# A change to a kernel

A Trainium2 kernel in raw Bass. Each change is traced through the code before it is run; then its result is given, and at the end why.

## The inputs

From the reference program:

~~~python
kernel_name = 'mk_xattn_ffn_d2_seqx_r8_496b78'
~~~

The reference program's inputs, by name, type and shape:

~~~text
x: float32 [64, 64, 256]
ctx_2048: float32 [64, 64, 256]
mask_BxS2_ik0: int32 [64, 64]
L0_xattn_W_q: float32 [64, 512]
L0_xattn_W_kv: float32 [64, 1024]
L0_xattn_W_out: float32 [512, 64]
L0_xattn_b_out: float32 [64]
L0_ffn_gate_w: float32 [16, 256]
L0_ffn_w1: float32 [16, 64, 256]
L0_ffn_w2: float32 [16, 256, 64]
L0_ffn_w3: float32 [16, 64, 256]
L0_ffn_ws_gate: float32 [256, 256]
L0_ffn_ws_up: float32 [256, 256]
L0_ffn_ws_down: float32 [256, 256]
L0_ffn_shared_gate_w: float32 [1, 256]
L1_xattn_Wq: float32 [256, 256]
L1_xattn_bq: float32 [256]
L1_xattn_Wk: float32 [256, 256]
L1_xattn_bk: float32 [256]
L1_xattn_Wv: float32 [256, 256]
L1_xattn_bv: float32 [256]
L1_xattn_Wo: float32 [256, 256]
L1_xattn_bo: float32 [256]
L1_xattn_ln_gamma: float32 [256]
L1_xattn_ln_beta: float32 [256]
L1_xattn_residual_scale: float32 []
L1_ffn_gate_w: float32 [32, 256]
L1_ffn_gate_b: float32 [32]
L1_ffn_w_gate: float32 [32, 256, 128]
L1_ffn_b_gate: float32 [32, 128]
L1_ffn_w_up: float32 [32, 256, 128]
L1_ffn_b_up: float32 [32, 128]
L1_ffn_w_down: float32 [32, 128, 256]
L1_ffn_b_down: float32 [32, 256]
~~~

## The kernel

This version passes the check below. Parts that the changes do not touch are left out, as marked.

~~~python
import concourse.bass as bass
from concourse import mybir
from contextlib import ExitStack
F32 = mybir.dt.float32
BF16 = mybir.dt.bfloat16
I32 = mybir.dt.int32
ALU = mybir.AluOpType
ACT = mybir.ActivationFunctionType
AX = mybir.AxisListType
P = 128
B, S, H = 64, 64, 256
T = B * S
NT = T // P
KT = H // P
EPS = 1e-5
A_HEADS = 8
A_DH = 64
A_N = H
LEAD = 2
class Phase:
# ... lines 21 to 28 left out
    def sbuf(self, name, shape, dt=F32):
        return self.ctx.enter_context(self.nc.sbuf_tensor(f"{self.name}_{name}", shape, dt))
    def psum(self, name, shape, dt=F32):
        return self.ctx.enter_context(self.nc.psum_tensor(f"{self.name}_{name}", shape, dt))
    def sem(self, name):
        semaphore = self.nc.alloc_semaphore(f"{self.name}_{name}")
        self.semaphores.append(semaphore)
        return semaphore
def setup_attention_weights(ph, block, nc, ins, sb):
# ... lines 38 to 41 left out
    ps = ph.psum("ps_fold", [P, 2, A_HEADS * S])
# ... lines 43 to 45 left out
    copied = ph.sem("copied")
    @block.sync
    def _(sp):
        for c in range(2):
            sp.dma_start(wq[:, :, c, :], ins["wq"]).then_inc(weights_in, 16)
            sp.dma_start(wv[:, :, c, :], ins["wv"]).then_inc(weights_in, 16)
            sp.dma_start(sb["b_out"][c * S:(c + 1) * S, :], ins["b_out"]).then_inc(weights_in, 16)
        sp.dma_start(wk[:, :, :], ins["wk"]).then_inc(weights_in, 16)
        sp.dma_start(wo[:, :, :], ins["wo"]).then_inc(weights_in, 16)
    @block.gpsimd
    def _(pool):
        pool.memset(sb["minus_half"][:, :], -0.5)
        pool.memset(sb["onesf"][:, :], 1.0)
        pool.memset(sb["ident"][:, :], 0.0).then_inc(zeroed, 1)
        pool.wait_ge(zeroed, 1)
        pool.affine_select(out=sb["ident"][:, :], in_=sb["ident"][:, :], compare_op=ALU.not_equal, fill=1.0,
                           base=0, pattern=[[-1, P]], channel_multiplier=1).then_inc(zeroed, 1)
    @block.tensor
    def _(pe):
        pe.wait_ge(weights_in, 16 * 8)
        for h in range(A_HEADS):
            nc.tensor.matmul(ps[:, 0, h * S:(h + 1) * S], wq[:, h, :, :].rearrange("d c s -> d (c s)"),
                             wk[:, h, :], start=True, stop=True)
        for h in range(A_HEADS):
            last = nc.tensor.matmul(ps[:, 1, h * S:(h + 1) * S], wv[:, h, :, :].rearrange("d c s -> d (c s)"),
                                    wo[:, h, :], start=True, stop=True)
# ... lines 72 to 353 stand in the diff
class Moe:
    def __init__(self, nc, name, experts, top, inner):
        self.name, self.E, self.K, self.I = name, experts, top, inner
        self.CAP = T + P
        self.NB = (T * top + experts * (P - 1)) // P + 1
        self.NB += -self.NB % 8
        self.spare = self.NB - T * top // P
# ... lines 361 to 364 left out
    def tables(self, ctx, nc):
        def sbt(name, shape, dt):
            return ctx.enter_context(nc.sbuf_tensor(self.name + name, shape, dt))
        E, K = self.E, self.K
        self.slots = sbt("_slots", [P, NT, K], F32)
# ... lines 370 to 379 left out
def zero_operands(ph, block, nc, sb, m0):
    zeroed = ph.sem("operands_zeroed")
    @block.vector
    def _(dve):
        nc.vector.memset(sb["bias1"][:, :, :], 0.0).then_inc(zeroed, 1)
        nc.vector.memset(sb["b_down"][:, :], 0.0).then_inc(zeroed, 1)
        nc.vector.memset(sb["term_ones"][:, :], 0.0).then_inc(zeroed, 1)
        nc.vector.memset(sb["w_down0"][m0.I:P, :, :], 0.0).then_inc(zeroed, 1)
        dve.wait_ge(zeroed, 4)
        nc.vector.memset(sb["term_ones"][0:TERMS, :], 1.0).then_inc(zeroed, 1)
        dve.wait_ge(zeroed, 5)
    return zeroed
def setup_constants(ph, block, nc, ins, sb, moes, zeroed):
    m0, m1 = moes
# ... lines 394 to 399 left out
    def _(pool):
# ... lines 401 to 407 left out
        nc.gpsimd.affine_select(out=sb["before"][:, :], in_=sb["before"][:, :], compare_op=ALU.is_gt, fill=0.0,
                                base=0, pattern=[[1, P]], channel_multiplier=-1).then_inc(made, 1)
        nc.gpsimd.affine_select(out=sb["upto"][:, :], in_=sb["upto"][:, :], compare_op=ALU.is_ge, fill=0.0,
                                base=0, pattern=[[1, P]], channel_multiplier=-1).then_inc(made, 1)
# ... lines 412 to 429 left out
    def _(sp):
        sp.dma_start(rest[:, 0, :], ins["bias_gu1"]).then_inc(bias_in, 16)
        sp.wait_ge(split, 2 * TERMS - 1)
        sp.wait_ge(zeroed, 2)
        sp.dma_start(sb["b_down"][0:m1.E, :], ins["b_down1"]).then_inc(spread, 16)
        for n in range(TERMS):
            sp.dma_start(sb["bias1"][n:n + 1, :, :], term[:, n, :]).then_inc(spread, 16)
        sp.wait_ge(spread, 16 * (TERMS + 1))
def block_tables(nc, sb, m):
    E, NB = m.E, m.NB
    with ExitStack() as ctx:
        ph = Phase(ctx, nc, f"{m.name}_tables")
# ... lines 442 to 449 left out
        ps = ph.psum("ps_tables", [P, 4, 512])
# ... lines 451 to 455 left out
        block = ctx.enter_context(nc.Block())
# ... lines 457 to 462 left out
            nc.tensor.matmul(ps[:, 2, 128:128 + E], blocks_wide[:, :], sb["before"][0:E, 0:E], start=True, stop=True)\
# ... lines 464 to 476 left out
        def _(act):
            act.activation(wexp[:, :, :], m.weights[:, :, :], ACT.Exp).then_inc(act_done, 1)
            pad(act, mybir.EngineType.Activation, 1)
# ... lines 480 to 513 left out
        def _(sp):
            pad(sp, mybir.EngineType.SP, 0)
            for s in padded:
                sp.wait_ge(s, 16 * (E // 2))
def experts(nc, sb, m, w_gu, w_down, bias, up_ones, activate):
    NB, I = m.NB, m.I
    BODY = 4
    NI = NB // (2 * BODY)
    with ExitStack() as ctx:
        ph = Phase(ctx, nc, f"{m.name}_experts")
# ... lines 524 to 531 left out
        ps_y = ph.psum("ps_y", [P, 2, 2, H])
        opened = ph.sem("opened")
        passed = ph.sem("passed")
        rows_loaded = [ph.sem(f"rows_loaded{n}") for n in range(BODY)]
        rows_stored = [ph.sem(f"rows_stored{n}") for n in range(2)]
        x_made, x_ready = ph.sem("x_made"), ph.sem("x_ready")
# ... lines 538 to 540 left out
        y_made, y_ready = ph.sem("y_made"), ph.sem("y_ready")
        act_sems = dict(gu_made=gu_made, clipped=clipped, function_ready=function_ready, steps=steps, a_ready=a_ready,
                        at_made=at_made)
        block = ctx.enter_context(nc.Block())
        LD = 4
        def done(eng, s, it, r):
            eng.wait_ge(s, it * BODY + (r + 1 + LD))
        def exists(it, r):
            return not isinstance(it, int) or 0 <= it * BODY + r < NB // 2
        def run(eng, step):
            for r in range(-2, BODY + 1):
                step(0, r)
            with eng.Fori(1, NI - 1) as it:
                for r in range(1, BODY + 1):
                    step(it, r)
            for r in range(1, BODY + 1):
                step(NI - 1, r)
# ... lines 558 to 616 left out
                        last = nc.tensor.transpose(ps_a[0:I, b * P:(b + 1) * P], work[:, r % 2, 3, b, :], sb["ident"][:, :])
# ... lines 618 to 684 left out
        I = work.shape[4]
# ... lines 686 to 690 left out
        I = work.shape[4]
# ... lines 692 to 696 left out
class ClippedSwish:
# ... lines 698 to 704 left out
    def product(nc, dve, done, it, q, ps_gu, work, s, body, between):
        I = work.shape[4]
# ... lines 707 to 721 left out
class Routing:
    def __init__(self, ctx, nc, sb, m, wg, bias):
        ph = Phase(ctx, nc, f"{m.name}_routing")
        E, K = m.E, m.K
        self.nc, self.sb, self.m, self.wg, self.bias = nc, sb, m, wg, bias
# ... lines 727 to 729 left out
        self.index = ph.sbuf("index", [P, GT, 8], mybir.dt.uint32)
# ... lines 731 to 737 left out
        self.ps = ph.psum("ps_logits", [P, 512])
# ... lines 739 to 748 left out
    STEPS = 9
    def step_done(self, dve, it, q, n):
        dve.wait_ge(self.steps, it * (2 * self.STEPS) + (self.STEPS * q + n))
# ... lines 752 to 758 left out
    def choose(self, dve, it, q, done):
        nc, m, K, E = self.nc, self.m, self.m.K, self.m.E
        done(dve, self.logits_made, it, q)
        ps = self.ps[:, 0:GT * self.W].rearrange("p (j e) -> p j e", j=GT)
# ... lines 763 to 773 left out
        dve.sem_inc(self.passed, 1)
# ... lines 775 to 777 left out
        nc.vector.tensor_tensor(m.weights[:, bass.ds((it * 2 + q) * GT, GT), :], self.top[:, :, 0:K],
                                self.top[:, :, 0:1].to_broadcast([P, GT, K]), ALU.subtract).then_inc(self.steps, 1)
# ... lines 780 to 795 left out
        nc, sb, m, E = self.nc, self.sb, self.m, self.m.E
# ... lines 797 to 799 left out
            nc.tensor.matmul(out, sb["before"][:, :], self.mask[:, j, :], start=True, stop=False)
# ... lines 801 to 804 left out
    def place_rows(self, dve, it, q, done):
        nc, m, K, E = self.nc, self.m, self.m.K, self.m.E
        done(dve, self.ranks_made, it, q)
        nc.vector.tensor_tensor(self.place[:, :, :], self.ps[:, 0:GT * E].rearrange("p (j e) -> p j e", j=GT),
                                m.region[:, :, :], ALU.add).then_inc(self.place_ready, 1)
# ... lines 810 to 821 left out
        nc.vector.tensor_reduce(self.slots_f[:, :], self.picked[:, :, :], AX.X, ALU.add).then_inc(self.steps, 1)
        self.step_done(dve, it, q, 9)
        nc.vector.tensor_copy(self.slots[:, q % 2, :], self.slots_f[:, :]).then_inc(self.slots_ready, 1)
        nc.vector.tensor_copy(m.slots[:, bass.ds((it * 2 + q) * GT, GT), :],
                              self.slots_f[:, :].rearrange("p (j k) -> p j k", j=GT))
    def scatter(self, pool, it, q, xn, tiles, done):
        K = self.m.K
        done(pool, self.slots_ready, it, q)
        pool.sem_inc(self.passed, 1)
        for j in tiles:
            for k in range(K):
                n = j * K + k
                pool.indirect_dma_start(self.m.rows_in, bass.IndirectOffsetOnAxis(ap=self.slots[:, q % 2, n:n + 1], axis=0),
                                        xn[:, j, :], None).then_inc(self.scattered[q % 2], 16)
    def mark_sent(self, pool, it, q):
        n = 16 * GT * self.m.K
        pool.wait_ge(self.scattered[q % 2], it * n + n * (q // 2 + 1))
        pool.sem_inc(self.rows_sent, 1)
    def start(self, pool, lead):
        for s in (self.logits_made, self.logits_ready, self.mask_ready, self.ranks_made, self.place_ready,
# ... lines 842 to 848 stand in the diff
        stats = ph.sbuf("stats", [P, GT, 6])
        mv = ph.sbuf("mean_var", [P, GT, 2])
        vare = ph.sbuf("var_eps", [P, GT])
        rstd = ph.sbuf("rstd", [P, GT])
        xn = ph.sbuf("xn", [P, 2, GT, H])
        xt = ph.sbuf("xt", [P, 2, KT, GN])
        silu = ph.sbuf("silu", [P, 2, GN])
        hidden = ph.sbuf("hidden", [P, 2, 2, GN])
        sg = ph.sbuf("sg", [P, GT])
        ps_x = ph.psum("ps_x", [P, KT, GN])
        ps_gu = ph.psum("ps_gu", [P, 2, 2, GN])
        ps_o = ph.psum("ps_o", [P, 2, H])
        rt = Routing(ctx, nc, sb, m, w["gate"], None)
        opened, passed = ph.sem("opened"), ph.sem("passed")
        rt.passed = passed
        norm_steps = ph.sem("norm_steps")
        rstd_ready, xn_ready = ph.sem("rstd_ready"), ph.sem("xn_ready")
# ... lines 866 to 868 left out
        h_ready = [ph.sem("h_ready0"), ph.sem("h_ready1")]
        sg_ready = ph.sem("sg_ready")
        o_made = [ph.sem("o_made0"), ph.sem("o_made1")]
        x_ready = [ph.sem("x_ready0"), ph.sem("x_ready1")]
        block = ctx.enter_context(nc.Block())
        def done(eng, s, it, q):
# ... lines 875 to 880 stand in the diff
            def transposes(it, q):
                done(pe, xn_ready, it, q)
                done(pe, xt_ready, it, q - 1)
                for j in range(GT):
                    for kt in range(KT):
                        last = nc.tensor.transpose(ps_x[:, kt, j * P:(j + 1) * P], xn[:, q % 2, j, kt * P:(kt + 1) * P],
                                                   sb["ident"][:, :])
                last.then_inc(xt_made, 1)
            def gate_up_half(it, q, f):
                done(pe, h_ready[f], it, q - 1)
                if f == 0:
                    done(pe, x_ready[1], it, q - 1)
                for u in range(2):
                    for kt in range(KT):
                        last = nc.tensor.matmul(ps_gu[:, f, u, :], w["shared_in"][:, u, kt, f * P:(f + 1) * P],
                                                xt[:, q % 2, kt, :], start=(kt == 0), stop=(kt == KT - 1))
                last.then_inc(gu_made[f], 1)
            def down(it, q, pair):
# ... lines 899 to 908 left out
                last.then_inc(o_made[pair], 1)
# ... lines 910 to 926 left out
        def _(act):
            act.wait_ge(opened, 1)
# ... lines 929 to 996 left out
            def step(it, q):
                if exists(it, q + 1):
                    norm_deviation(nc, pool, sb, it, q + 1, vare, rstd, norm_steps, xn_ready, rstd_ready, done)
                if exists(it, q) and not (isinstance(it, int) and it * 2 + q == 0):
                    rt.mark_sent(pool, it, q - 1)
                rt.scatter(pool, it, q, xn[:, q % 2, :, :], range(GT), done)
# ... lines 1003 to 1011 left out
def norm_statistics(nc, dve, x_sb, it, q, stats, mv, vare, norm_steps, passed):
    base = it * 6 + 3 * q
    for j in range(GT):
        last = nc.vector.bn_stats(stats[:, j, :], x_sb[:, bass.ds((it * 2 + q) * GT + j, 1), :].rearrange("p a n -> p (a n)"))
# ... lines 1016 to 1019 left out
        last = nc.vector.bn_aggr(mv[:, j, :], stats[:, j, :])
# ... lines 1021 to 1028 left out
def norm_apply(nc, dve, x_sb, it, q, mv, rstd, xn, rstd_ready, xn_ready, done, free):
    done(dve, rstd_ready, it, q)
    free()
    for j in range(GT):
        last = nc.vector.tensor_scalar(xn[:, j, :],
                                       x_sb[:, bass.ds((it * 2 + q) * GT + j, 1), :].rearrange("p a n -> p (a n)"),
                                       mv[:, j, 0:1], rstd[:, j:j + 1], ALU.subtract, ALU.mult)
    last.then_inc(xn_ready, 1)
# ... lines 1037 to 1046 left out
        base = it * 6 + 3 * q
# ... lines 1048 to 1064 left out
        ph = Phase(ctx, nc, "combine0")
# ... lines 1066 to 1070 left out
        opened, passed = ph.sem("opened"), ph.sem("passed")
        staged, steps, used = ph.sem("slots_staged"), ph.sem("sum_steps"), ph.sem("rows_used")
        gathered = [ph.sem(f"gathered{j}") for j in range(GT)]
        block = ctx.enter_context(nc.Block())
# ... lines 1075 to 1129 left out
        ph = Phase(ctx, nc, "attn1")
        x_sb, ident = sb["x"], sb["ident"]
# ... lines 1132 to 1148 left out
        rsum = ph.sbuf("rsum", [P, C_HALF, 2])
# ... lines 1150 to 1156 left out
        ps_s = ph.psum("ps_s", [P, KT, 512])
# ... lines 1158 to 1160 left out
        opened, passed = ph.sem("opened"), ph.sem("passed")
        rt.passed = passed
        loaded = [ph.sem("ct_loaded0"), ph.sem("ct_loaded1")]
# ... lines 1164 to 1178 left out
        BODY = 2 * GT
        block = ctx.enter_context(nc.Block())
# ... lines 1181 to 1196 left out
        def run(eng, step):
            for r in range(BODY):
                step(0, r)
            with eng.Fori(1, NG // 2 - 1) as it:
                for r in range(BODY):
                    step(it, r)
            for r in range(BODY + 2 * GT + 2):
                step(NG // 2 - 1, r)
        @block.sync
        def _(sp):
            def load(it, q):
                sp.dma_start(ct[:, q % 2, :, :], ins["ctx_t"][:, :, bass.ds((it * 2 + q) * GN, GN)]).then_inc(loaded[q % 2], 16)
# ... lines 1209 to 1230 left out
            def values(it, r, u):
                ct_loaded(it, r // GT)
                use_done(pe, bank_free, it, u - 1)
                for kt in range(KT):
                    last = nc.tensor.matmul(ps_q[:, 0:H], ct[:, (r // GT) % 2, kt, (r % GT) * P:(r % GT + 1) * P],
                                            w["v"][:, kt, :], start=(kt == 0), stop=(kt == KT - 1))
                last.then_inc(bank_made, 1)
            def project(it, q, f, u, weights, source):
                use_done(pe, bank_free, it, u - 1)
                for kt in range(KT):
                    last = nc.tensor.matmul(ps_q[:, :], weights[:, kt, f * P:(f + 1) * P], source[:, kt, :],
                                            start=(kt == 0), stop=(kt == KT - 1))
                last.then_inc(bank_made, 1)
            def queries(it, q, f, u):
                gdone(pe, xt_ready, it, q)
                project(it, q, f, u, w["q"], xt)
# ... lines 1247 to 1354 left out
            def copy_transposed(it, q, out, made, ready, reader):
                gdone(act, made, it, q)
                reader(it, q)
                last = nc.scalar.activation(out[:, :, :], ps_x[:, :, :], ACT.Copy)
                last.then_inc(ready, 1)
# ... lines 1360 to 1543 left out
def setup_attention1(ph, block, nc, ins, sb, w):
    mask_i = ph.sbuf("mask_i", [P, NT], I32)
    rs = ph.sbuf("rs_in", [P, 1])
    bv = ph.sbuf("bv_in", [P, KT])
# ... lines 1548 to 1550 left out
    loaded, steps, masked = ph.sem("weights_loaded"), ph.sem("scale_steps"), ph.sem("mask_steps")
# ... lines 1552 to 1584 left out
    def _(pe):
        pe.wait_ge(loaded, 16 * 14)
        pe.wait_ge(steps, 1)
        for kt in range(KT):
            last = nc.tensor.matmul(ps_b[:, 0:H], bv_wide[:, kt, :], w["o"][:, kt, :], start=(kt == 0), stop=(kt == KT - 1))
        last.then_inc(bias_made, 1)
    @block.gpsimd
    def _(pool):
# ... lines 1593 to 1599 left out
        nc.gpsimd.affine_select(out=head_mask[:, :], in_=head_mask[:, :], compare_op=ALU.is_gt, fill=0.0,
                                base=C_DH, pattern=[[C_DH, C_HALF]], channel_multiplier=-1).then_inc(made, 1)
        pool.wait_ge(made, 3)
def combine1(nc, sb, m, out):
    K, E = m.K, m.E
    with ExitStack() as ctx:
        ph = Phase(ctx, nc, "combine1")
# ... lines 1607 to 1613 left out
        ps_t = ph.psum("ps_t", [P, GT, P])
        ps_b = ph.psum("ps_b", [P, GT, 512])
        find = SlotFinder(ph, nc, m)
        opened, passed = ph.sem("opened"), ph.sem("passed")
# ... lines 1618 to 1622 left out
        block = ctx.enter_context(nc.Block())
# ... lines 1624 to 1644 left out
                        last = nc.tensor.transpose(ps_t[0:E, j, :], by_expert[:, j, :], sb["ident"][:, :])
# ... lines 1646 to 1653 left out
        def _(act):
            act.wait_ge(opened, 1)
            with act.Fori(0, NG // 2) as it:
                for q in range(2):
                    act.wait_ge(we_t_made, it * 2 + (q + 1))
                    nc.scalar.activation(by_expert_t[0:E, q, :, :], ps_t[0:E, :, :], ACT.Copy).then_inc(we_t_ready, 1)
        @block.vector
        def _(dve):
# ... lines 1662 to 1665 left out
            def stage(it, q):
# ... lines 1667 to 1671 left out
                nc.vector.tensor_tensor(weighted[:, :, :].rearrange("p (j k) e -> p j k e", j=GT),
                                        find.onehot[:, :, :].rearrange("p (j k) e -> p j k e", j=GT),
                                        m.weights[:, bass.ds((it * 2 + q) * GT, GT), :].unsqueeze(3)
                                        .to_broadcast([P, GT, K, E]), ALU.mult).then_inc(weight_steps, 1)
# ... lines 1676 to 1678 left out
                nc.vector.tensor_reduce(by_expert[:, :, :], weighted[:, :, :].rearrange("p (j k) e -> p j e k", j=GT),
                                        AX.X, ALU.add).then_inc(weight_steps, 1)
            def tile(it, q, j):
# ... lines 1682 to 1687 left out
                base = it * (2 * GT * K) + (q * GT + j) * K
                nc.vector.tensor_tensor(acc[:, j, 1, :], x, ps_b[:, j, 0:H], ALU.add).then_inc(steps, 1)
                for k in range(K):
                    into = x if k == K - 1 else acc[:, j, k % 2, :]
                    dve.wait_ge(steps, base + (k + 1))
# ... lines 1693 to 1708 left out
            dve.wait_ge(used, NT + GT)
        @block.sync
        def _(sp):
            with sp.Fori(0, NT) as t:
                sp.wait_ge(used, t + (GT + 1))
                sp.sem_inc(passed, 1)
                sp.dma_start(out[bass.ds(t * P, P), :], sb["x"][:, bass.ds(t, 1), :].rearrange("p a n -> p (a n)"))\
                  .then_inc(stored, 16)
            sp.wait_ge(stored, 16 * NT)
def build_program(nc, ins, out):
    with ExitStack() as ctx:
        def sbt(name, shape, dt=F32):
            return ctx.enter_context(nc.sbuf_tensor(name, shape, dt))
        m0 = Moe(nc, "l0", experts=16, top=2, inner=64)
        m1 = Moe(nc, "l1", experts=32, top=4, inner=128)
        sb = dict(x=sbt("x_sb", [P, NT, H]), ident=sbt("ident", [P, P]), minus_half=sbt("minus_half", [P, 1]),
# ... lines 1725 to 1728 left out
                  b_out=sbt("b_out", [P, 1]))
# ... lines 1730 to 1735 left out
        w_down1 = sbt("w_down1", [P, m1.E, H])
        later_loaded = ctx.enter_context(nc.semaphore("later_loaded"))
        with ExitStack() as layer0:
            def sb0(name, shape, dt=F32):
                return layer0.enter_context(nc.sbuf_tensor(name, shape, dt))
            m0.tables(layer0, nc)
            w0 = dict(gate=sb0("w0_gate", [P, KT, m0.E + 1]), shared_in=sb0("w0_shared_in", [P, 2, KT, H]),
                      shared_out=sb0("w0_shared_out", [P, 2, H]))
            w_gu0 = sb0("w_gu0", [P, m0.E, KT, 2 * m0.I])
            w_down0 = sb0("w_down0", [P, m0.E, H])
# ... lines 1746 to 1756 stand in the diff
                    block = setup.enter_context(nc.Block())
                    zeroed = zero_operands(phases[0], block, nc, sb, m0)
                    setup_attention_weights(phases[0], block, nc, ins, sb)
                    setup_attention1(phases[1], block, nc, ins, sb, w1)
# ... lines 1761 to 1769 stand in the diff
        with nc.sbuf_tensor("w_gu1", [P, m1.E, KT, 2 * m1.I], F32) as w_gu1:
            half = m1.E // 2
# ... lines 1772 to 1778 stand in the diff
    with nc.Block() as block:
        @block.sync
        def _(sp):
            sp.wait_ge(semaphore, count)
def _heads(w):
    return w.reshape(64, 8, 64).transpose(2, 1, 0)
def _rows(w):
    return w.T.reshape(KT, P, -1).transpose(1, 0, 2)
def _layouts(a):
# ... lines 1788 to 1792 left out
    return {
        "x": a["x"].reshape(T, H), "ctx": a["ctx_2048"],
        "ctx_keys": a["ctx_2048"].reshape(NT, 2, S, KT, P).transpose(0, 4, 1, 3, 2),
# ... lines 1796 to 1814 left out
def kernel(**inputs):
# ... lines 1816 to 1819 left out
    arrays, ins = {}, {}
    for name, a in _layouts({n: np.asarray(a) for n, a in inputs.items()}).items():
        arrays["in_" + name] = np.ascontiguousarray(a)
        ins[name] = nc.dram_tensor("in_" + name, a.shape, mybir.dt.from_np(a.dtype), kind="ExternalInput").ap()
# ... lines 1824 to 1827 left out
~~~

## The check

Each version is built for the chip and then run in the instruction-level simulator with its race detector on. The run must end, and the outputs must be finite and agree with the reference within bounds. A version can fail by a data race, a semaphore race, a deadlock, NaN or inf, wrong values, a read of memory that it has not written, or a refusal by the build. The simulator fills memory that was never written with NaN and refuses most reads of bytes that still belong to an earlier tile.

## Change 1, to the kernel above

~~~diff
--- before.py
+++ after.py
@@ -72,282 +72,266 @@
         last.then_inc(folded, 1)
     @block.vector
     def _(dve):
-        nc.vector.memset(sb["a_bd"][:, :, :, :], 0.0).then_inc(copied, 1)
         dve.wait_ge(folded, 1)
-        dve.wait_ge(copied, 1)
-        for c in range(2):
-            half = slice(c * S, (c + 1) * S)
-            nc.vector.tensor_scalar(sb["a_bd"][half, c, :, :].rearrange("p g n -> p (g n)"), ps[half, 0, :],
-                                    float(A_DH) ** -0.5, None, ALU.mult).then_inc(copied, 1)
-            nc.vector.tensor_copy(sb["bv"][half, :, :],
-                                  ps[half, 1, :].rearrange("p (g c s) -> p g c s", c=2, s=S)[:, :, c, :]).then_inc(copied, 1)
-        dve.wait_ge(copied, 5)
+        nc.vector.tensor_scalar(sb["a_dup"][:, :], ps[:, 0, :], float(A_DH) ** -0.5, None, ALU.mult).then_inc(copied, 1)
+        nc.vector.tensor_copy(sb["b_dup"][:, :], ps[:, 1, :]).then_inc(copied, 1)
+        dve.wait_ge(copied, 2)
         dve.wait_ge(weights_in, 16 * 8)
-def attention0(nc, ins, sb, later=(), later_written=None):
-    STEPS = 8
-    TOTAL = NT * STEPS
-    BODY = 2 * STEPS
+def attention0(nc, ins, sb, scratch, later=(), later_written=None):
+    TILE = 4
+    TOTAL = NT * TILE
+    BODY = 2 * TILE
     with ExitStack() as ctx:
         ph = Phase(ctx, nc, "attn0")
-        x_sb, a_bd, bv, ctx_d, ident = sb["x"], sb["a_bd"], sb["bv"], sb["ctx_d"], sb["ident"]
+        x_sb, a_dup, b_dup, ctx_d, ident = sb["x"], sb["a_dup"], sb["b_dup"], sb["ctx_d"], sb["ident"]
         xn = ph.sbuf("xn", [P, 2, A_N])
         stats = ph.sbuf("stats", [P, 6])
         mv = ph.sbuf("mean_var", [P, 2])
         vare = ph.sbuf("var_eps", [P, 1])
         rstd = ph.sbuf("rstd", [P, 1])
-        q_sb = ph.sbuf("q_sb", [P, 2, A_N])
-        prob = ph.sbuf("prob", [P, 2, 4, A_N])
+        q_sb = ph.sbuf("q_sb", [P, 2, 2, A_N])
+        vb = ph.sbuf("vb", [P, 2, KT, 2, A_HEADS * S])
+        prob = scratch[:, 0:16, :].rearrange("p (s c) n -> p s c n", s=4)
+        prob_t = scratch[:, 16:32, :].rearrange("p (i b h k) n -> p i b h k n", i=2, b=2, h=2)
         negmax = ph.sbuf("negmax", [P, 2, 4])
         sums = ph.sbuf("sums", [P, 2, 4])
         rsum = ph.sbuf("rsum", [P, 2, 4])
-        prob_t = ph.sbuf("prob_t", [P, 2, 2, 2, A_N])
-        ctx_keys = ph.sbuf("ctx_keys", [P, 2, 2, 2, S])
-        y_sb = ph.sbuf("y_sb", [P, 4, A_N])
         ps_s = ph.psum("ps_s", [P, 2, 4, A_N])
-        ps_t = ph.psum("ps_t", [P, 2, 2, A_N])
-        ps_qo = ph.psum("ps_qo", [P, 2, A_N])
-        ps_y = ph.psum("ps_y", [P, 512])
+        ps_t = ph.psum("ps_t", [P, 2, KT, A_N])
+        ps_qo = ph.psum("ps_qo", [P, 2, 2 * A_N])
         loaded = [ph.sem("tile_loaded0"), ph.sem("tile_loaded1")]
         ln_steps = ph.sem("ln_steps")
         rstd_ready = ph.sem("rstd_ready")
         xn_ready = ph.sem("xn_ready")
         q_made, q_ready = ph.sem("q_made"), ph.sem("q_ready")
+        v_made, v_ready = ph.sem("v_made"), ph.sem("v_ready")
         s_made, max_ready, exp_ready = ph.sem("s_made"), ph.sem("max_ready"), ph.sem("exp_ready")
         rsum_ready, prob_ready = ph.sem("rsum_ready"), ph.sem("prob_ready")
         t_made, t_ready = ph.sem("t_made"), ph.sem("t_ready")
-        y_made, y_ready = ph.sem("y_made"), ph.sem("y_ready")
         o_made, x_ready = ph.sem("o_made"), ph.sem("x_ready")
-        opened = ph.sem("opened")
         passed = ph.sem("passed")
         block = ctx.enter_context(nc.Block())
-        def step_done(eng, s, it, r):
-            eng.wait_ge(s, it * BODY + (r + 1 + LEAD))
-        def two_done(eng, s, it, p):
-            eng.wait_ge(s, it * (BODY // 2) + (p + 1 + LEAD))
-        def tile_done(eng, s, it, q):
-            eng.wait_ge(s, it * 2 + (q + 1 + LEAD))
-        def tile_loaded(eng, it, q):
-            eng.wait_ge(loaded[q % 2], it * 64 + 64 * (q // 2 + 1))
-        def exists(it, r):
-            return not isinstance(it, int) or 0 <= it * BODY + r < TOTAL
-        def run(eng, step):
-            for r in range(2):
-                step(0, r)
+        def done(eng, s, it, per, index):
+            if isinstance(it, int):
+                if it * per + index >= 0:
+                    eng.wait_ge(s, it * per + index + 1)
+            else:
+                eng.wait_ge(s, it * per + (index + 1))
+        def pair_done(eng, s, it, p):
+            done(eng, s, it, BODY, p)
+        def step_done(eng, s, it, n):
+            done(eng, s, it, 2 * BODY, n)
+        def tile_done(eng, s, it, t):
+            done(eng, s, it, 2, t)
+        def tile_loaded(eng, it, t):
+            eng.wait_ge(loaded[t % 2], it * 48 + 48 * (t // 2 + 1))
+        def exists(it, p):
+            return not isinstance(it, int) or 0 <= it * BODY + p < TOTAL
+        def run(eng, period):
+            for r in range(-4, 2):
+                period(0, r)
             with eng.Fori(0, NT // 2 - 1) as it:
                 for r in range(2, BODY + 2):
-                    step(it, r)
-            for r in range(2, BODY + 2):
-                step(NT // 2 - 1, r)
+                    period(it, r)
+            for r in range(2, BODY + 1):
+                period(NT // 2 - 1, r)
         @block.sync
         def _(sp):
-            sp.wait_ge(opened, 1)
-            def load(it, q):
-                tile = it * 2 + q
+            def load(it, t):
+                tile = it * 2 + t
                 for c in range(2):
-                    sp.dma_start(ctx_d[c * S:(c + 1) * S, q % 2, :, :],
+                    sp.dma_start(ctx_d[c * S:(c + 1) * S, t % 2, :, :],
                                  ins["ctx"][bass.ds(tile * 2, 2), :, :].rearrange("b s n -> s b n"))\
-                      .then_inc(loaded[q % 2], 16)
-                sp.dma_start(ctx_keys[:, q % 2, :, :, :],
-                             ins["ctx_keys"][bass.ds(tile, 1), :, :, :, :].rearrange("a p b k s -> (a p) b k s"))\
-                  .then_inc(loaded[q % 2], 16)
+                      .then_inc(loaded[t % 2], 16)
                 sp.dma_start(x_sb[:, bass.ds(tile, 1), :].rearrange("p a n -> p (a n)"),
-                             ins["x"][bass.ds(tile * P, P), :]).then_inc(loaded[q % 2], 16)
+                             ins["x"][bass.ds(tile * P, P), :]).then_inc(loaded[t % 2], 16)
             load(0, 0)
             load(0, 1)
             for into, source in later:
                 sp.dma_start(into, source).then_inc(later_written, 16)
             with sp.Fori(0, NT // 2 - 1) as it:
-                for q in range(2):
-                    step_done(sp, s_made, it, q * STEPS + STEPS - 1)
+                for t in range(2):
+                    step_done(sp, s_made, it, 2 * TILE * t + 2 * TILE - 1)
                     sp.sem_inc(passed, 1)
-                    step_done(sp, y_made, it, q * STEPS + STEPS - 1)
-                    sp.sem_inc(passed, 1)
-                    tile_done(sp, xn_ready, it, q)
-                    sp.sem_inc(passed, 1)
-                    load(it, q + 2)
+                    load(it, t + 2)
         @block.tensor
         def _(pe):
-            pe.wait_ge(opened, 1)
-            def queries(it, r):
-                tile_done(pe, xn_ready, it, r // STEPS)
-                step_done(pe, q_ready, it, r - 1)
-                if exists(it, r - 7):
-                    two_done(pe, x_ready, it, (r - 7) // 2)
-                nc.tensor.matmul(ps_qo[:, 0, :], a_bd[:, r % 2, r % STEPS // 2, :], xn[:, (r // STEPS) % 2, :],
-                                 start=True, stop=True).then_inc(q_made, 1)
-            def scores(it, r):
-                tile_loaded(pe, it, r // STEPS)
-                step_done(pe, q_ready, it, r)
-                step_done(pe, exp_ready, it, r - 2)
+            def queries(it, p):
+                tile_done(pe, xn_ready, it, p // TILE)
+                pair_done(pe, v_ready, it, p)
+                pair_done(pe, x_ready, it, p - 4)
+                for b in range(2):
+                    half = slice(b * S, (b + 1) * S)
+                    last = nc.tensor.matmul(ps_qo[:, b, A_N:2 * A_N], a_dup[half, p % TILE * P:(p % TILE + 1) * P],
+                                            xn[half, p // TILE % 2, :], start=True, stop=True)
+                last.then_inc(q_made, 1)
+            def values(it, v):
+                t, c = v // TILE, v % TILE
+                kt, part = c % KT, c // KT
+                tile_loaded(pe, it, t)
+                pair_done(pe, q_ready, it, v - 1)
+                for b in range(2):
+                    half = slice(b * S, (b + 1) * S)
+                    last = nc.tensor.matmul(ps_qo[:, b, A_N:2 * A_N], ctx_d[half, t % 2, b, kt * P:(kt + 1) * P],
+                                            b_dup[half, part * A_N:(part + 1) * A_N], start=True, stop=True)
+                last.then_inc(v_made, 1)
+            def scores(it, n):
+                p, b = n // 2, n % 2
+                pair_done(pe, q_ready, it, p)
+                step_done(pe, exp_ready, it, n - 2)
                 for qt in range(2):
                     for h in range(2):
                         half = slice(h * S, (h + 1) * S)
-                        last = nc.tensor.matmul(ps_s[:, r % 2, 2 * h + qt, :], q_sb[half, r % 2, qt * P:(qt + 1) * P],
-                                                ctx_d[half, (r // STEPS) % 2, r % 2, :], start=True, stop=True)
+                        last = nc.tensor.matmul(ps_s[:, b, 2 * h + qt, :], q_sb[half, p % 2, b, qt * P:(qt + 1) * P],
+                                                ctx_d[half, p // TILE % 2, b, :], start=True, stop=True)
                 last.then_inc(s_made, 1)
-            def project(it, r):
-                step_done(pe, y_ready, it, r)
-                if exists(it, r + 5):
-                    step_done(pe, q_ready, it, r + 5)
-                for b in range(2):
-                    last = nc.tensor.matmul(ps_qo[b * S:(b + 1) * S, 1, :], bv[:, r % STEPS // 2, :],
-                                            y_sb[:, (r - 1 + b) % 4, :], start=True, stop=True)
-                last.then_inc(o_made, 1)
-            def transposes(it, r):
-                step_done(pe, prob_ready, it, r)
-                step_done(pe, t_ready, it, r - 1)
+            def transposes(it, n):
+                step_done(pe, prob_ready, it, n)
+                step_done(pe, t_ready, it, n - 1)
                 for h in range(2):
-                    for kt in range(2):
+                    for kt in range(KT):
                         for qt in range(2):
                             last = nc.tensor.transpose(ps_t[:, h, kt, qt * P:(qt + 1) * P],
-                                                       prob[:, r % 2, 2 * h + qt, kt * P:(kt + 1) * P], ident[:, :])
+                                                       prob[:, n % 4, 2 * h + qt, kt * P:(kt + 1) * P], ident[:, :])
                 last.then_inc(t_made, 1)
-            def context_sums(it, r):
-                step_done(pe, t_ready, it, r)
-                step_done(pe, y_ready, it, r - 1)
-                for kt in range(2):
-                    for h in range(2):
-                        last = nc.tensor.matmul(ps_y[h * S:(h + 1) * S, 0:A_N], ctx_keys[:, (r // STEPS) % 2, r % 2, kt, :],
-                                                prob_t[:, r % 2, h, kt, :], start=(kt == 0), stop=(kt == 1))
-                last.then_inc(y_made, 1)
-            def step(it, r):
+            def outputs(it, p):
+                step_done(pe, t_ready, it, 2 * p + 1)
+                if exists(it, p + 4):
+                    pair_done(pe, v_ready, it, p + 4)
+                for h in range(2):
+                    head = p % TILE * 2 + h
+                    for kt in range(KT):
+                        for b in range(2):
+                            last = nc.tensor.matmul(ps_qo[b * S:(b + 1) * S, 0, 0:A_N],
+                                                    vb[:, p // TILE % 2, kt, b, head * S:(head + 1) * S],
+                                                    prob_t[:, p % 2, b, h, kt, :],
+                                                    start=(h == 0 and kt == 0), stop=(h == 1 and kt == KT - 1))
+                last.then_inc(o_made, 1)
+            def period(it, r):
+                if exists(it, r + 2):
+                    queries(it, r + 2)
+                if exists(it, r + 1):
+                    scores(it, 2 * r + 2)
                 if exists(it, r + 3):
-                    queries(it, r + 3)
-                if exists(it, r + 2):
-                    scores(it, r + 2)
-                if r % 2 == 1 and exists(it, r - 2):
-                    project(it, r - 2)
+                    values(it, r + 3)
+                if exists(it, r + 1):
+                    scores(it, 2 * r + 3)
                 if exists(it, r):
-                    transposes(it, r)
+                    transposes(it, 2 * r)
                 if exists(it, r - 1):
-                    context_sums(it, r - 1)
-            queries(0, 0)
-            queries(0, 1)
-            scores(0, 0)
-            queries(0, 2)
-            scores(0, 1)
-            run(pe, step)
+                    outputs(it, r - 1)
+                if exists(it, r):
+                    transposes(it, 2 * r + 1)
+            run(pe, period)
         @block.scalar
         def _(act):
-            act.wait_ge(opened, 1)
-            def copy_queries(it, r):
-                step_done(act, q_made, it, r)
-                step_done(act, s_made, it, r - 2)
-                nc.scalar.activation(q_sb[:, r % 2, :], ps_qo[:, 0, :], ACT.Copy).then_inc(q_ready, 1)
-            def copy_sums(it, r):
-                step_done(act, y_made, it, r)
-                if exists(it, r - 4):
-                    two_done(act, o_made, it, (r - 4) // 2)
-                nc.scalar.activation(y_sb[:, r % 4, :], ps_y[:, 0:A_N], ACT.Copy).then_inc(y_ready, 1)
-            def exps(it, r):
-                step_done(act, max_ready, it, r)
-                step_done(act, t_made, it, r - 2)
-                step_done(act, rsum_ready, it, r - 2)
+            def copy_queries(it, p):
+                pair_done(act, q_made, it, p)
+                step_done(act, s_made, it, 2 * p - 3)
+                nc.scalar.activation(q_sb[:, p % 2, :, :], ps_qo[:, :, A_N:2 * A_N], ACT.Copy).then_inc(q_ready, 1)
+            def copy_values(it, v):
+                t, c = v // TILE, v % TILE
+                kt, part = c % KT, c // KT
+                pair_done(act, v_made, it, v)
+                pair_done(act, o_made, it, t * TILE - 5)
+                nc.scalar.activation(vb[:, t % 2, kt, :, part * A_N:(part + 1) * A_N], ps_qo[:, :, A_N:2 * A_N], ACT.Copy)\
+                    .then_inc(v_ready, 1)
+            def exps(it, n):
+                step_done(act, max_ready, it, n)
+                step_done(act, t_made, it, n - 4)
+                step_done(act, rsum_ready, it, n - 2)
                 for c in range(4):
-                    last = nc.scalar.activation(prob[:, r % 2, c, :], ps_s[:, r % 2, c, :], ACT.Exp,
-                                                bias=negmax[:, r % 2, c:c + 1], accum_out=sums[:, r % 2, c:c + 1])
+                    last = nc.scalar.activation(prob[:, n % 4, c, :], ps_s[:, n % 2, c, :], ACT.Exp,
+                                                bias=negmax[:, n % 2, c:c + 1], accum_out=sums[:, n % 2, c:c + 1])
                 last.then_inc(exp_ready, 1)
-            def step(it, r):
-                if exists(it, r - 2):
-                    copy_sums(it, r - 2)
+            def period(it, r):
+                if exists(it, r + 2):
+                    copy_queries(it, r + 2)
                 if exists(it, r + 3):
-                    copy_queries(it, r + 3)
-                if exists(it, r + 2):
-                    exps(it, r + 2)
-            copy_queries(0, 0)
-            copy_queries(0, 1)
-            exps(0, 0)
-            copy_queries(0, 2)
-            exps(0, 1)
-            run(act, step)
+                    copy_values(it, r + 3)
+                for b in range(2):
+                    if exists(it, r + 1):
+                        exps(it, 2 * r + 2 + b)
+            run(act, period)
         @block.vector
         def _(dve):
-            dve.wait_ge(opened, 1)
-            def norm_statistics(it, q):
-                tile = x_sb[:, bass.ds(it * 2 + q, 1), :].rearrange("p a n -> p (a n)")
-                base = it * 6 + 3 * q
-                tile_loaded(dve, it, q)
+            def norm_statistics(it, t):
+                tile = x_sb[:, bass.ds(it * 2 + t, 1), :].rearrange("p a n -> p (a n)")
+                base = it * 6 + 3 * t
+                tile_loaded(dve, it, t)
                 nc.vector.bn_stats(stats[:, :], tile).then_inc(ln_steps, 1)
                 dve.wait_ge(ln_steps, base + 1)
                 dve.sem_inc(passed, 1)
                 nc.vector.bn_aggr(mv[:, :], stats[:, :]).then_inc(ln_steps, 1)
                 dve.wait_ge(ln_steps, base + 2)
                 nc.vector.tensor_scalar(vare[:, :], mv[:, 1:2], EPS, None, ALU.add).then_inc(ln_steps, 1)
-            def norm_apply(it, q):
-                tile = x_sb[:, bass.ds(it * 2 + q, 1), :].rearrange("p a n -> p (a n)")
-                tile_done(dve, rstd_ready, it, q)
-                if not (isinstance(it, int) and it * 2 + q < 2):
-                    step_done(dve, q_made, it, (q - 2) * STEPS + STEPS - 1)
-                nc.vector.tensor_scalar(xn[:, q % 2, :], tile, mv[:, 0:1], rstd[:, 0:1],
+            def norm_apply(it, t):
+                tile = x_sb[:, bass.ds(it * 2 + t, 1), :].rearrange("p a n -> p (a n)")
+                tile_done(dve, rstd_ready, it, t)
+                pair_done(dve, q_made, it, t * TILE - 5)
+                nc.vector.tensor_scalar(xn[:, t % 2, :], tile, mv[:, 0:1], rstd[:, 0:1],
                                         ALU.subtract, ALU.mult).then_inc(xn_ready, 1)
-            def maxima(it, r):
-                step_done(dve, s_made, it, r)
-                step_done(dve, exp_ready, it, r - 2)
-                nc.vector.tensor_reduce(negmax[:, r % 2, :], ps_s[:, r % 2, :, :], AX.X, ALU.max,
+            def maxima(it, n):
+                step_done(dve, s_made, it, n)
+                nc.vector.tensor_reduce(negmax[:, n % 2, :], ps_s[:, n % 2, :, :], AX.X, ALU.max,
                                         negate=True).then_inc(max_ready, 1)
-            def reciprocals(it, r):
-                step_done(dve, exp_ready, it, r)
-                step_done(dve, prob_ready, it, r - 2)
-                nc.vector.reciprocal(rsum[:, r % 2, :], sums[:, r % 2, :]).then_inc(rsum_ready, 1)
-            def copy_transposed(it, r):
-                step_done(dve, t_made, it, r)
-                step_done(dve, y_made, it, r - 2)
-                nc.vector.tensor_copy(prob_t[:, r % 2, :, :, :], ps_t[:, :, :, :]).then_inc(t_ready, 1)
+            def reciprocals(it, n):
+                step_done(dve, exp_ready, it, n)
+                step_done(dve, prob_ready, it, n - 2)
+                nc.vector.reciprocal(rsum[:, n % 2, :], sums[:, n % 2, :]).then_inc(rsum_ready, 1)
+            def copy_transposed(it, n):
+                step_done(dve, t_made, it, n)
+                pair_done(dve, o_made, it, n // 2 - 2)
+                nc.vector.tensor_copy(prob_t[:, n // 2 % 2, n % 2, :, :, :], ps_t[:, :, :, :]).then_inc(t_ready, 1)
             def residual(it, p):
-                tile = x_sb[:, bass.ds(it * 2 + p // 4, 1), :].rearrange("p a n -> p (a n)")
-                two_done(dve, o_made, it, p)
-                two_done(dve, x_ready, it, p - 1)
-                if p % 4 == 3:
-                    nc.vector.scalar_tensor_tensor(out=tile, in0=ps_qo[:, 1, :], scalar=sb["b_out"][:, 0:1], in1=tile,
+                tile = x_sb[:, bass.ds(it * 2 + p // TILE, 1), :].rearrange("p a n -> p (a n)")
+                pair_done(dve, o_made, it, p)
+                pair_done(dve, x_ready, it, p - 1)
+                if p % TILE == TILE - 1:
+                    nc.vector.scalar_tensor_tensor(out=tile, in0=ps_qo[:, 0, 0:A_N], scalar=sb["b_out"][:, 0:1], in1=tile,
                                                    op0=ALU.add, op1=ALU.add).then_inc(x_ready, 1)
                 else:
-                    nc.vector.tensor_tensor(tile, ps_qo[:, 1, :], tile, ALU.add).then_inc(x_ready, 1)
-            def step(it, r):
-                if exists(it, r + 2):
-                    maxima(it, r + 2)
+                    nc.vector.tensor_tensor(tile, ps_qo[:, 0, 0:A_N], tile, ALU.add).then_inc(x_ready, 1)
+            def period(it, r):
+                for b in range(2):
+                    if exists(it, r + 1):
+                        maxima(it, 2 * r + 2 + b)
+                if exists(it, r):
+                    copy_transposed(it, 2 * r)
                 if exists(it, r + 1):
-                    reciprocals(it, r + 1)
-                if r % 2 == 1 and exists(it, r - 2):
-                    residual(it, (r - 3) // 2)
+                    reciprocals(it, 2 * r + 2)
+                if exists(it, r - 1):
+                    residual(it, r - 1)
                 if exists(it, r):
-                    copy_transposed(it, r)
-                if r % STEPS == 1 and exists(it, r + STEPS):
-                    norm_statistics(it, r // STEPS + 1)
-                if r % STEPS == 3 and exists(it, r + STEPS):
-                    norm_apply(it, r // STEPS + 1)
-            norm_statistics(0, 0)
-            norm_apply(0, 0)
-            maxima(0, 0)
-            maxima(0, 1)
-            reciprocals(0, 0)
-            run(dve, step)
-            two_done(dve, x_ready, NT // 2 - 1, BODY // 2 - 1)
+                    copy_transposed(it, 2 * r + 1)
+                if exists(it, r + 1):
+                    reciprocals(it, 2 * r + 3)
+                if r % TILE == 0 and exists(it, r + TILE):
+                    norm_statistics(it, r // TILE + 1)
+                if r % TILE == 1 and exists(it, r + TILE):
+                    norm_apply(it, r // TILE + 1)
+            run(dve, period)
+            pair_done(dve, x_ready, NT // 2 - 1, BODY - 1)
         @block.gpsimd
         def _(pool):
-            for s in (rstd_ready, xn_ready, q_made, q_ready, s_made, max_ready, exp_ready, rsum_ready, prob_ready,
-                      t_made, t_ready, o_made, y_made, y_ready, x_ready):
-                pool.sem_inc(s, LEAD)
-            pool.sem_inc(opened, 1)
-            def normalise(it, r):
-                step_done(pool, rsum_ready, it, r)
-                nc.gpsimd.tensor_tensor(prob[:, r % 2, :, :], prob[:, r % 2, :, :],
-                                        rsum[:, r % 2, :].unsqueeze(2).to_broadcast([P, 4, A_N]),
+            def normalise(it, n):
+                step_done(pool, rsum_ready, it, n)
+                nc.gpsimd.tensor_tensor(prob[:, n % 4, :, :], prob[:, n % 4, :, :],
+                                        rsum[:, n % 2, :].unsqueeze(2).to_broadcast([P, 4, A_N]),
                                         ALU.mult).then_inc(prob_ready, 1)
-            def inverse_deviation(it, q):
-                pool.wait_ge(ln_steps, it * 6 + 3 * (q + 1))
-                tile_done(pool, xn_ready, it, q - 1)
+            def inverse_deviation(it, t):
+                pool.wait_ge(ln_steps, it * 6 + 3 * (t + 1))
+                tile_done(pool, xn_ready, it, t - 1)
                 nc.gpsimd.tensor_tensor(rstd[:, :], vare[:, :], sb["minus_half"][:, :], ALU.pow)\
                     .then_inc(rstd_ready, 1)
-            def step(it, r):
-                normalise(it, r)
-                if r % STEPS == 2 and exists(it, r + STEPS):
-                    inverse_deviation(it, r // STEPS + 1)
-            inverse_deviation(0, 0)
-            with pool.Fori(0, NT // 2 - 1) as it:
-                for r in range(BODY):
-                    step(it, r)
-            for r in range(BODY):
-                step(NT // 2 - 1, r)
+            def period(it, r):
+                if exists(it, r + 1):
+                    normalise(it, 2 * r + 2)
+                if r % TILE == 1 and exists(it, r + TILE):
+                    inverse_deviation(it, r // TILE + 1)
+                if exists(it, r + 1):
+                    normalise(it, 2 * r + 3)
+            run(pool, period)
 GT = 4
 NG = NT // GT
 GN = GT * P
@@ -842,7 +826,7 @@
                   self.slots_ready):
             pool.sem_inc(s, lead)
         pool.sem_inc(self.rows_sent, lead)
-def shared_expert(nc, sb, m, w):
+def shared_expert(nc, sb, m, w, later, later_written):
     with ExitStack() as ctx:
         ph = Phase(ctx, nc, "shared")
         x_sb = sb["x"]
@@ -875,6 +859,10 @@
             eng.wait_ge(s, it * 2 + (q + 1 + LEAD))
         def exists(it, q):
             return not isinstance(it, int) or it * 2 + q < NG
+        @block.sync
+        def _(sp):
+            for into, source in later:
+                sp.dma_start(into, source).then_inc(later_written, 16)
         @block.tensor
         def _(pe):
             pe.wait_ge(opened, 1)
@@ -1746,11 +1734,11 @@
             sb["w_down0"] = w_down0
             later = [(w0["gate"][:, :, :], ins["w0_gate"]), (w0["shared_in"][:, :, :, :], ins["shared_in"]),
                      (w0["shared_out"][:, :, :], ins["shared_out"]), (w_gu0[:, :, :, :], ins["w_gu0"]),
-                     (w_down0[0:m0.I, :, :], ins["w_down0"]), (w_down1[:, :, :], ins["w_down1"])]
+                     (w_down0[0:m0.I, :, :], ins["w_down0"])]
             with ExitStack() as attention:
                 def sba(name, shape):
                     return attention.enter_context(nc.sbuf_tensor(name, shape, F32))
-                sb.update(a_bd=sba("a_bd", [P, 2, A_HEADS // 2, P]), bv=sba("bv", [P, A_HEADS // 2, S]),
+                sb.update(a_dup=sba("a_dup", [P, A_HEADS * S]), b_dup=sba("b_dup", [P, A_HEADS * S]),
                           ctx_d=sba("ctx_d", [P, 2, 2, A_N]))
                 with ExitStack() as setup:
                     phases = [Phase(setup, nc, name) for name in ("fold", "setup1", "constants")]
@@ -1761,9 +1749,9 @@
                     setup_constants(phases[2], block, nc, ins, sb, (m0, m1), zeroed)
                 later += [(m.rows_in[m.E * m.CAP:m.E * m.CAP + m.spare * P, :].rearrange("(c p) h -> p c h", p=P),
                            sb["zeros"][:, :].unsqueeze(1).to_broadcast([P, m.spare, H])) for m in (m0, m1)]
-                attention0(nc, ins, sb, later, later_loaded)
+                attention0(nc, ins, sb, w_down1, later, later_loaded)
             wait_for(nc, later_loaded, 16 * len(later))
-            shared_expert(nc, sb, m0, w0)
+            shared_expert(nc, sb, m0, w0, ((w_down1[:, :, :], ins["w_down1"]),), later_loaded)
             block_tables(nc, sb, m0)
             experts(nc, sb, m0, w_gu0, w_down0, None, None, Swish)
             combine0(nc, sb, m0)
@@ -1772,7 +1760,7 @@
             attention1(nc, ins, sb, m1, w1, w_gu1,
                        [(w_gu1[:, c:c + half, :, :], ins["w_gu1"][:, c:c + half, :, :]) for c in (0, half)], later_loaded)
             block_tables(nc, sb, m1)
-            wait_for(nc, later_loaded, 16 * (len(later) + 2))
+            wait_for(nc, later_loaded, 16 * (len(later) + 3))
             experts(nc, sb, m1, w_gu1, w_down1, sb["bias1"], sb["term_ones"], ClippedSwish)
         combine1(nc, sb, m1, out)
 def wait_for(nc, semaphore, count):
~~~

### Trace

1. Hunks, in order.
   - Fold: `a_bd`, `bv` become `a_dup`, `b_dup` [P,512]; the memset goes, and the `copied` count goes from 5 to 2.
   - attention0: the step becomes a head pair (TILE=4, BODY=8, TOTAL=128). `prob` and `prob_t` live in `scratch` (w_down1). `vb`, `v_made` and `v_ready` are new. `ps_y`, `y_sb`, `ctx_keys`, `opened` and the LEAD increments go. `ps_qo` grows to two banks.
   - shared_expert: gains a sync DMA of w_down1.
   - build_program: w_down1 leaves `later`, new allocations, last wait `len(later) + 3`.

2. Space. PSUM: ps_s takes 8 KiB (banks 0-3 of the phase), ps_t 4 KiB, ps_qo 4 KiB, so 16 KiB, exactly eight banks. SBUF: gone are a_bd 4096, bv 1024, q_sb 2048, prob 8192, prob_t 8192, ctx_keys 2048 and y_sb 4096, 29696 in all. Added are a_dup 2048, b_dup 2048, q_sb 4096 and vb 16384, 24576 in all. Usage falls.

3. Fold values. Rows of `ps` are (c s) with both halves equal, because wq and wv are loaded twice. `a_dup[half, ...]` against `xn[half, ...]` contracts 64 rows of batch b, as the block-diagonal form did. Values give ctx[b]^T B in four pieces: v%4 = 0..3 gives (kt,part) = (0,0),(1,0),(0,1),(1,1), which fills 512 columns for both kt. `head = p % TILE * 2 + h` selects matching columns. prob_t holds keys on partitions and queries on columns. The algebra agrees, including the residual's b_out once per tile, at p%4 = 3.

4. Row tiles. Queries and values with b=0 and b=1 use rows 0-63 and 64-127. Could they meet in one bank? `ps_qo[:, b, A_N:2 * A_N]` puts b=0 in bank 0 of ps_qo and b=1 in bank 1, so they do not. Scores write bank 2b+h of ps_s, one row tile per bank. Outputs contract all 128 rows and put b on partitions 64b, thus separate quadrants. Their two `start` matmuls clear different zero regions, and the group is contiguous in PE order.

5. Slots. `vb` slot t%2 was last read by pair 4(t-2)+3 = 4t-5, and copy_values waits o_made for `t * TILE - 5`. `q_sb` slot p%2 was last read by scores 2(p-2)+1 = 2p-3, the index awaited. `prob` n%4 waits t_made n-4. prob_t waits o_made n//2-2. xn waits q_made 4t-5. The removed exp_ready wait in maxima is carried by s_made(n), since scores(n) waits exp_ready(n-2). outputs(4t) waits v_ready(4t+4), so all four value pieces of the tile are present.

6. First trips. At r=-4 DVE does statistics(0). At r=-3 Pool makes rstd(0), DVE applies, and PE does values(0). At r=-2 PE waits xn_ready(0) and v_ready(0), then does queries(0), then values(1) after q_ready(0). At r=-1: queries(1), scores(0), values(2), scores(1). At r=0 transposes begin, and at r=1 outputs(0). No negative index waits on an integer trip. In Fori, o_made with index -1 becomes a wait for it*8+0, satisfied by completed pairs.

7. Middle trip for deadlock, period r. PE: queries(r+2) needs x_ready(r-2) from the previous period. ACT copies it, values(r+3) follows, then scores. DVE maxima feed exps, transposes(2r) need the prior period's prob_ready, outputs(r-1) need t_ready(2r-1), then transposes(2r+1) need t_ready(2r). DVE does copy_transposed(2r), reciprocals(2r+2), residual(r-1), copy_transposed(2r+1) in a compatible order. Loads wait s_made 8t+7 and bring tile t+2 before its statistics; loaded counts climb by 48 per tile with no mixing. No cycle appears.

8. Who shares ps_qo bank 0? PE writes queries and values in columns 256-511 and outputs in 0-255; ACT reads 256-511; DVE reads 0-255. The Trainium skill's PSUM page says two engines on one bank and quadrant collide even at disjoint columns, reads included. In the steady state the chain is queries(r+2), q_ready, values(r+3), v_ready(r+3), outputs(r-1), x_ready(r-1), queries(r+3). It is strictly serial, and its link before outputs is `if exists(it, p + 4): pair_done(pe, v_ready, it, p + 4)`.

9. The last trip, it=15, base 120. At r=5, queries(7) is pair 127, and ACT gets copy_queries(7). `exists(it, r + 3)` is 128 < 128, false: no values and no copy. outputs(4) has `exists(it, 8)` false, so no v_ready wait. Does something else order copy_queries(7) before outputs(4)? PE in between has scores(12) and (13): q_ready for pair 6, exp_ready 10 and 11. ACT does exps(10), exps(11) in period 4, before copy_queries(7), so those say nothing about it. transposes(10) waits prob_ready(10), whose chain is rsum_ready(10) and exp_ready(10), again earlier. outputs(4) waits t_ready(9), DVE work of period 4. The first q_ready(7) wait is in scores(14), period 6.

10. So PE's `ps_qo[b * S:(b + 1) * S, 0, 0:A_N]` write and ACT's `ps_qo[:, :, A_N:2 * A_N]` read of pair 127 share bank 0 with nothing between them. DVE's residual(4) read is unordered with that ACT read too. In time the copy should normally finish during scores(13), so values likely stay right; the flaw is one of order and bank, not of bytes.

11. Hand-over of w_down1. attention0 ends after x_ready of the last pair, which implies the last outputs read prob_t. `wait_for` covers 7 DMAs, then shared adds one and attention1 two: 16*(7+3) matches the last wait. The final use follows it.

12. Weighing. Arithmetic, slots, space and progress close. The open place is the tail bank 0 pair of step 9, present on every run of the program as a missing order, though it needs a detector that judges by bank and by semaphore order rather than by simulated time. The forecast is a PSUM bank conflict reported near the end of attention0, with a pass as the main alternative.

Verdict before the run: it fails with a data race (chance of passing: 42 in 100).

### Result

The version failed with a data race.

~~~text
PsumBankConflict: PSUM bank conflict (core 0): PE WRITE(attn0_ps_qo) and the earlier Activation READ(attn0_ps_qo) both use PSUM bank 6, partitions 0-31, and nothing orders them: the earlier instruction is Activation instruction #1264 and engine PE is only synchronized with Activation instructions through #1263.
Prior Instruction I-1567 : ACT Activation wait:S[attn0_s_made]>=252 out=[dt.float32@attn0_q_sb_set+512:[[1024, 128], [1, 512]]] in=[dt.float32@attn0_ps_qo_set+256:[[1024, 128], [512, 2], [1, 256]], 0, 1, 0] func=ActivationFunctionType.Copy  update:S[attn0_q_ready]++1
Current Instruction I-1119 :  PE Matmult wait:S[attn0_t_ready]>=250 out=[dt.float32@attn0_ps_qo_set:[[1024, 64], [1, 256]]] in=[dt.float32@w_down1_set+4096:[[8192, 128], [1, 256]], dt.float32@attn0_vb_set+2048:[[4096, 128], [1, 64]]] start_tensor_calc=True stop_tensor_calc=False tile_size=(128, 64) tile_position=(0, 0) 
~~~

## Trying a fix

Step 9 found this: Activation #1264, with `attn0_s_made` >= 252, is `copy_queries` of pair 127, and the PE write, with `attn0_t_ready` >= 250, is `outputs` of pair 124. That call skips its `v_ready` wait and needs `q_ready` of `p + 3` instead.

~~~diff
--- before.py
+++ after.py
@@ -199,4 +199,6 @@
                 if exists(it, p + 4):
                     pair_done(pe, v_ready, it, p + 4)
+                elif exists(it, p + 3):
+                    pair_done(pe, q_ready, it, p + 3)
                 for h in range(2):
                     head = p % TILE * 2 + h
~~~

Only pair 124 takes the new branch and waits for `q_ready` >= 128. That copy needs `queries` of pair 127 and `scores` 251, both earlier on PE, so no cycle arises. Later outputs follow `scores` of pair 127, which already wait for it, and `t_ready` of `2 * p + 1` follows the preceding residual on DVE. No space or count changes. The remaining risk is a separate fault hidden until now, which keeps a pass likely but not certain. Chance of passing: 88 in 100.

The patched version passed the check.

The run confirms that the `q_ready` wait closes the reported pair and that no further fault was hidden behind it; the patched version was not run on a chip. The patch cures the fault. It gives up the overlap of one `outputs` call with the last query copy, which the shared bank forbids anyway, and keeps the whole change. No other place needs mending.

## Why change 1 failed

The deciding rule is from the Trainium skill's PSUM page: two engines on one bank and quadrant collide even at disjoint columns. A chip would raise `PSUM_COLLISION` and mostly corrupt the read whenever the two overlap; whether they overlap in time was not run. The old `project` had a similar guard, but `scores(15)` stood before its `project(11)` and waited for the last `q_ready`.

The trace in hindsight. The forecast was right. Steps 8 and 9 decided it: the serial chain, then its missing link in the last trip.

Step 10 is false in "DVE's residual(4) read is unordered with that ACT read too". In period 5 DVE runs `reciprocals(it, 2 * r + 2)` before `residual(it, r - 1)`; it waits `exp_ready` of step 12 (value 253), and `exps(12)` follows `copy_queries(7)` on ACT. That second pair is ordered in the failing version already, so the patched version has no such fault either.

Step 5's "outputs(4t) waits v_ready(4t+4)" is false for the last tile, where `exists(it, p + 4)` is false at p=4. Its four value pieces are present because `queries(7)`, earlier on PE, waits `v_ready` of pair 127. Step 7's "values(r+3) follows, then scores" misplaces `scores(it, 2 * r + 2)`, which PE runs before `values(it, r + 3)`; the finding of no cycle stands.

Step 10's "should normally finish during scores(13)" is a timing guess, not run. The result settles step 12's doubt: the detector judges by bank and semaphore order.

To carry over. When a software-pipelined kernel lets two engines share a quadrant of a PSUM bank and orders them through a wait guarded by `exists(...)`, walk the last trip where the guard turns false and find which remaining wait, earlier in that engine's order, still covers the other engine's last access.
